# A change to a kernel

A Trainium2 kernel in Tile for eight cores. Each change is traced through the code before it is run; then its result is given, and at the end why.

## The kernel

This version passes the check below.

~~~python
from concourse import mybir
import concourse.bass as bass
from concourse.libnrt import PhysicalAddress, get_dma_mask_from_physical, logical_to_physical_core_id
from concourse.masks import make_identity, make_upper_triangular
F32 = mybir.dt.float32
BF = mybir.dt.bfloat16
I16 = mybir.dt.int16
I32 = mybir.dt.int32
A = mybir.ActivationFunctionType
ALU = mybir.AluOpType
AX = mybir.AxisListType
ET = mybir.EngineType
GROUPS = [list(range(8))]
N_CHUNK = 4
CH = 512
DA_BUFS = 11
COUNTS = [6, 9, 9, 8]
PM_BUFS = 3
def input_shard_spec():
    q = ("core_b", "hbm")
    return {
        "L0_attn_x": ("core_a", q, None),
        "L0_attn_dt_projs_weight": (q, None),
        "L0_attn_dt_projs_bias": (q,),
        "L0_attn_A_logs": (q, None),
        "L0_attn_Ds": (q,),
    }
def kernel(tc, ins, outs):
    nc = tc.nc
    v, s, g, pe, sy = nc.vector, nc.scalar, nc.gpsimd, nc.tensor, nc.sync
    x_d = ins["L0_attn_x"]
    out = outs[0]
    pid = nc.partition_id()
    b4 = (pid // 4) * 4
    q4 = (pid % 4) * 4
    yd = nc.dram_tensor("y_all", [2048, 8, 64], BF)
    scr = nc.dram_tensor("scratch", [2, 64], BF)
    xs = nc.dram_tensor("x_sorted", [2048, 128], BF)
    bcd = nc.dram_tensor("bc_rows", [N_CHUNK, 32, CH], BF)
    pd = nc.dram_tensor("p_rows", [8, 512], BF)
    with (
        tc.tile_pool(name="const", bufs=1) as cp,
        tc.tile_pool(name="head", bufs=1) as hp,
        tc.tile_pool(name="wts", bufs=3) as wp,
        tc.tile_pool(name="big", bufs=2) as bp,
        tc.tile_pool(name="work", bufs=3) as kp,
        tc.tile_pool(name="ps", bufs=1, space=bass.MemoryType.PSUM) as ps,
        tc.tile_pool(name="ph", bufs=4, space=bass.MemoryType.PSUM) as ph,
        tc.tile_pool(name="pa", bufs=1, space=bass.MemoryType.PSUM) as pa,
    ):
        every = cp.tile([128, 4, 8, 256], BF, name="every")
        rec_o = hp.tile([128, 8, 4, 8], BF, name="rec_o")
        rec_u = bp.tile([128, 8, 4, 64], BF, name="rec_u", tag="pm", bufs=PM_BUFS)
        rec_d = bp.tile([128, 8, 4, 64], BF, name="rec_d", tag="pm", bufs=PM_BUFS)
        with tc.collective(replica_groups=GROUPS,
                           shared_outs=[rec_o[:], rec_u[:], rec_d[:], yd.ap()[:, :, :], every[:]],
                           sems=11) as cc, tc.manual_schedule():
            body(tc, nc, ins, out, cc, pid, b4, q4, yd, bcd, pd, scr, xs, cp, hp, wp, bp, kp, ps, ph, pa,
                 every, rec_o, rec_u, rec_d)
def body(tc, nc, ins, out, cc, pid, b4, q4, yd, bcd, pd, scr, xs, cp, hp, wp, bp, kp, ps, ph, pa,
         every, rec_o, rec_u, rec_d):
    v, s, g, pe, sy = nc.vector, nc.scalar, nc.gpsimd, nc.tensor, nc.sync
    x_d = ins["L0_attn_x"]
    wsm = hp.tile([128, 256], BF, name="wsm")
    x_sb = cp.tile([128, 4, 256], BF, name="x_sb")
    wg = hp.tile([128, 2, 8], BF, name="wg")
    dtw = hp.tile([64, 128], BF, name="dtw")
    alog = hp.tile([128, 8], BF, name="alog")
    dtb16 = hp.tile([128, 1], BF, name="dtb16")
    ds16 = hp.tile([64, 1], BF, name="ds16")
    v.memset(dtw[:], 0.0)
    xv = x_d[0].rearrange("(j p) d -> p j d", p=128)
    sy.dma_start(out=x_sb[:, 0:2], in_=xv[:, 0:2])
    s.dma_start(out=wsm[0:64, :], in_=ins["L0_attn_x_proj_weight"][:, :])
    sy.dma_start(out=x_sb[:, 2:4], in_=xv[:, 2:4])
    s.dma_start(out=wsm[64:72, :], in_=ins["L0_attn_means"][:, :])
    s.dma_start(out=wsm[72:88, :], in_=ins["L0_attn_prompt_weight"][:, :])
    s.preload_act_table_set("natural_log_exp_and_others")
    sy.dma_start(out=wg[:], in_=ins["L0_ffn_w_gate"].rearrange("(k p) e -> p k e", p=128))
    wts = {}
    def load_w(e):
        w1 = wp.tile([128, 2, 512], BF, name="w1", tag="w1")
        w3 = wp.tile([128, 2, 512], BF, name="w3", tag="w3")
        w2 = wp.tile([128, 4, 256], BF, name="w2", tag="w2")
        sy.dma_start(out=w1[:], in_=ins["L0_ffn_w1"][e].rearrange("(k p) h -> p k h", p=128))
        sy.dma_start(out=w3[:], in_=ins["L0_ffn_w3"][e].rearrange("(k p) h -> p k h", p=128))
        sy.dma_start(out=w2[:], in_=ins["L0_ffn_w2"][e].rearrange("(k p) d -> p k d", p=128))
        wts[e] = (w1, w3, w2)
    sy.dma_start(out=dtw[:, 64:96], in_=ins["L0_attn_dt_projs_weight"][:, :])
    for h in range(2):
        sy.dma_start(out=alog[64 * h : 64 * h + 64, :], in_=ins["L0_attn_A_logs"][:, 8 * h : 8 * h + 8])
        sy.dma_start(out=dtb16[64 * h : 64 * h + 64, :], in_=ins["L0_attn_dt_projs_bias"][:].unsqueeze(1))
    sy.dma_start(out=ds16[:], in_=ins["L0_attn_Ds"][:].unsqueeze(1))
    ident = cp.tile([128, 128], BF, name="ident")
    make_identity(nc, ident[:])
    ones = hp.tile([128, 128], BF, name="ones")
    v.memset(ones[:], 1.0)
    eps = hp.tile([128, 1], F32, name="eps")
    v.memset(eps[:], 1e-5)
    ones_f = hp.tile([128, 128], F32, name="ones_f")
    v.memset(ones_f[:], 1.0)
    dmat = cp.tile([128, 64], BF, name="dmat")
    v.memset(dmat[:], 0.0)
    desc = hp.tile([128, 8], F32, name="desc")
    g.iota(out=desc[:], pattern=[[-1, 8]], base=8, channel_multiplier=0, allow_small_or_imprecise_dtypes=True)
    ranks = hp.tile([128, 8], F32, name="ranks")
    g.iota(out=ranks[:], pattern=[[1, 8]], base=0, channel_multiplier=0, allow_small_or_imprecise_dtypes=True)
    upper = hp.tile([128, 128], BF, name="upper")
    make_upper_triangular(nc, upper[:], val=1.0, diag=False)
    iota = cp.tile([128, 2048], I16, name="iota")
    g.iota(out=iota[:], pattern=[[1, 2048]], base=0, channel_multiplier=0)
    s2 = cp.tile([128, 64], BF, name="s2")
    g.tensor_tensor(out=s2[:], in0=ident[:, 0:64], in1=ident[:, 64:128], op=ALU.add)
    lu = cp.tile([128, 2, 64], BF, name="lu")
    for h in range(2):
        g.tensor_copy(out=lu[:, h], in_=ident[:, 0:64])
    selp = cp.tile([8, 128], BF, name="selp")
    g.tensor_copy(out=selp[:], in_=ident[0:8, 0:1].broadcast_to([8, 128]))
    wall = cp.tile([128, 2, 96], BF, name="wall")
    tps = []
    for k in range(2):
        tp = ph.tile([128, 128], BF, name="tp", tag="h")
        pe.transpose(tp[:, 0:88], wsm[0:88, 128 * k : 128 * k + 128], ident[0:88, 0:88])
        tps.append(tp)
    xT = hp.tile([128, 2, 512], BF, name="xT")
    txs = [ph.tile([128, 512], BF, name="tx", tag="h") for k in range(2)]
    for j in range(4):
        for k in range(2):
            pe.transpose(txs[k][:, 128 * j : 128 * j + 128], x_sb[:, j, 128 * k : 128 * k + 128], ident[:])
    for k in range(2):
        v.tensor_copy(out=wall[:, k, 0:88], in_=tps[k][:, 0:88])
    v.tensor_copy(out=wall[:, :, 88:96], in_=wg[:])
    for k in range(2):
        s.copy(out=xT[:, k], in_=txs[k][:])
    st = hp.tile([128, 4, 6], F32, name="st")
    mv = hp.tile([128, 4, 2], F32, name="mv")
    for j in range(2):
        v.bn_stats(out=st[:, j], in_=x_sb[:, j])
    msq = hp.tile([128, 2, 8], F32, name="msq")
    v.tensor_tensor(out=msq[:], in0=wall[:, :, 64:72], in1=wall[:, :, 64:72], op=ALU.mult)
    for j in range(2, 4):
        v.bn_stats(out=st[:, j], in_=x_sb[:, j])
    sums = ph.tile([128, 128], F32, name="sums", tag="h")
    for k in range(2):
        pe.matmul(sums[:, 0:96], ones[:], wall[:, k], start=(k == 0), stop=(k == 1))
    nrm = ph.tile([128, 128], F32, name="nrm", tag="h")
    for k in range(2):
        pe.matmul(nrm[:, 0:8], ones_f[:], msq[:, k], start=(k == 0), stop=(k == 1))
    gp = ps.tile([128, 4, 96], F32, name="gp", tag="pp")
    for j in range(4):
        for k in range(2):
            pe.matmul(gp[:, j], xT[:, k, 128 * j : 128 * j + 128], wall[:, k], start=(k == 0), stop=(k == 1))
    invn = hp.tile([128, 8], F32, name="invn")
    v.tensor_scalar(out=invn[:], in0=nrm[:, 0:8], scalar1=1e-24, scalar2=None, op0=ALU.max)
    s.activation(out=invn[:], in_=invn[:], func=A.Ln)
    s.activation(out=invn[:], in_=invn[:], func=A.Exp, scale=-0.5)
    for j in range(4):
        v.bn_aggr(out=mv[:, j], in_=st[:, j])
    sums_sb = hp.tile([128, 96], F32, name="sums_sb")
    v.tensor_copy(out=sums_sb[:], in_=sums[:, 0:96])
    nmean = hp.tile([128, 4], F32, name="nmean")
    v.tensor_scalar(out=nmean[:], in0=mv[:, :, 0], scalar1=-1.0, scalar2=None, op0=ALU.mult)
    rstd = hp.tile([128, 4], F32, name="rstd")
    s.activation(out=rstd[:], in_=mv[:, :, 1], func=A.Ln, bias=eps[:])
    s.activation(out=rstd[:], in_=rstd[:], func=A.Exp, scale=-0.5)
    sinv = hp.tile([128, 8], F32, name="sinv")
    v.tensor_tensor(out=sinv[:], in0=sums_sb[:, 64:72], in1=invn[:], op=ALU.mult)
    B48 = [128, 4, 8]
    def bc8(ap):
        return ap.unsqueeze(2).broadcast_to(B48)
    def bc4(ap):
        return ap.unsqueeze(1).broadcast_to(B48)
    sc0 = hp.tile(B48, F32, name="sc0")
    v.tensor_tensor(out=sc0[:], in0=bc8(nmean[:]), in1=bc4(sinv[:]), op=ALU.mult)
    def first_argmax(val, onehot, name):
        mx = hp.tile([128, 4], F32, name=name + "_mx")
        v.tensor_reduce(out=mx[:], in_=val, axis=AX.X, op=ALU.max)
        eq = hp.tile(B48, F32, name=name + "_eq")
        v.tensor_tensor(out=eq[:], in0=val, in1=bc8(mx[:]), op=ALU.is_ge)
        v.tensor_tensor(out=eq[:], in0=eq[:], in1=bc4(desc[:]), op=ALU.mult)
        m2 = hp.tile([128, 4], F32, name=name + "_m2")
        v.tensor_reduce(out=m2[:], in_=eq[:], axis=AX.X, op=ALU.max)
        v.tensor_tensor(out=onehot, in0=eq[:], in1=bc8(m2[:]), op=ALU.is_equal)
        return mx
    sc = hp.tile(B48, F32, name="sc")
    v.tensor_tensor(out=sc[:], in0=gp[:, :, 64:72], in1=bc4(invn[:]), op=ALU.mult)
    v.tensor_tensor(out=sc[:], in0=sc[:], in1=sc0[:], op=ALU.add)
    oh = hp.tile(B48, BF, name="oh")
    first_argmax(sc[:], oh[:], "bk")
    so, su, sd = cc.sems[0:3]
    ko = cc.remote_dma_broadcast_einops(rec_o[:], oh[:], remote_sem=so, repeat="R p j k -> S p R j k")
    pay_u = bp.tile([128, 8, 4, 64], BF, name="pay_u", tag="pm", bufs=PM_BUFS)
    xn = hp.tile([128, 4, 256], BF, name="xn")
    for j in range(4):
        v.tensor_scalar(out=xn[:, j], in0=x_sb[:, j], scalar1=nmean[:, j : j + 1], scalar2=rstd[:, j : j + 1],
                        op0=ALU.add, op1=ALU.mult)
    xn_v = xn[:].rearrange("p j (q c) -> p q j c", q=4)
    v.tensor_copy(out=pay_u[:, 0:4], in_=xn_v)
    nmr = hp.tile([128, 4], F32, name="nmr")
    g.tensor_tensor(out=nmr[:], in0=nmean[:], in1=rstd[:], op=ALU.mult)
    f = hp.tile([128, 4, 96], F32, name="f")
    for j in range(4):
        g.tensor_scalar(out=f[:, j], in0=sums_sb[:], scalar1=nmr[:, j : j + 1], scalar2=None, op0=ALU.mult)
    g.tensor_copy(out=pay_u[:, 4:8], in_=xn_v)
    ku = cc.remote_dma_broadcast_einops(
        rec_u[:].rearrange("p r j c -> p r (j c)"),
        pay_u[:].rearrange("p r j c -> p (r j c)"),
        remote_sem=su, rearrange="R p (S f) -> S p R f")
    cps = ph.tile([128, 128], F32, name="cps", tag="h")
    for k in range(2):
        pe.matmul(cps[0:8, 0:16], wall[:, k, 64:72], wall[:, k, 72:88], start=(k == 0), stop=(k == 1))
    cprm = hp.tile([8, 16], BF, name="cprm")
    s.copy(out=cprm[:], in_=cps[0:8, 0:16])
    to = ph.tile([128, 512], BF, name="to", tag="h")
    for j in range(4):
        pe.transpose(to[0:8, 128 * j : 128 * j + 128], oh[:, j], ident[:])
    ohT = hp.tile([8, 512], BF, name="ohT")
    s.copy(out=ohT[:], in_=to[0:8, :])
    prm = ph.tile([128, 4, 16], F32, name="prm", tag="h")
    xnT = cp.tile([128, 2, 512], BF, name="xnT")
    tns = []
    tn = ph.tile([128, 512], BF, name="tn", tag="h")
    for j in range(4):
        pe.transpose(tn[:, 128 * j : 128 * j + 128], xn[:, j, 0:128], ident[:])
    s.copy(out=xnT[:, 0], in_=tn[:])
    for j in range(4):
        pe.matmul(prm[:, j], ohT[:, 128 * j : 128 * j + 128], cprm[:], start=True, stop=True)
    tn = ph.tile([128, 512], BF, name="tn", tag="h")
    for j in range(4):
        pe.transpose(tn[:, 128 * j : 128 * j + 128], xn[:, j, 128:256], ident[:])
    s.copy(out=xnT[:, 1], in_=tn[:])
    pay_d = hp.tile([128, 4, 64], BF, name="pay_d")
    for j in range(4):
        v.scalar_tensor_tensor(out=f[:, j], in0=gp[:, j], scalar=rstd[:, j : j + 1], in1=f[:, j],
                               op0=ALU.mult, op1=ALU.add)
    v.tensor_copy(out=pay_d[:, :, 0:48], in_=f[:, :, 0:48])
    v.tensor_tensor(out=pay_d[:, :, 48:64], in0=f[:, :, 48:64], in1=prm[:], op=ALU.add)
    kd = cc.remote_dma_broadcast_einops(rec_d[:], pay_d[:], remote_sem=sd, repeat="R p j c -> S p R j c")
    sy.dma_start(out=scr.ap()[0:1, :], in_=pay_d[0:1, 0, :])
    for e in range(3):
        load_w(e)
    lg = f[:, :, 88:96]
    pms, pps, feats, bcs, deltas, dus, das, hhs, hcs, yps, zps, zas = ({} for _ in range(12))
    PG = 4
    def build_p(cs, t):
        w = CH * len(cs)
        grp = 2048 // w
        if t % grp == 0:
            pms[cs, t // grp] = bp.tile([128, grp, w], BF, name="pm", tag="pm", bufs=PM_BUFS)
        v.tensor_scalar(out=pms[cs, t // grp][:, t % grp], in0=iota[:, CH * cs[0] : CH * cs[0] + w],
                        scalar1=pos[:, t : t + 1], scalar2=None, op0=ALU.is_equal)
    def permute(cs, t):
        grp = 2048 // (CH * len(cs))
        for i, c in enumerate(cs):
            if t == 0:
                pool, tag = (ps, "pp") if i == 0 else (ph, "h")
                pps[c] = pool.tile([128, CH], F32, name="pp", tag=tag)
            pe.matmul(pps[c][:], feat_t[:, t], pms[cs, t // grp][:, t % grp, CH * i : CH * i + CH],
                      start=(t == 0), stop=(t == 15))
    def feature(c):
        if c > 0:
            pps[c] = ps.tile([128, CH], BF, name="pp", tag="pp")
            for i in range(4):
                pe.transpose(pps[c][:, 128 * i : 128 * i + 128], xsr[:, 4 * (c - 1) + i], ident[:])
        feats[c] = bp.tile([128, CH], BF, name="feat", tag="feat", bufs=N_CHUNK)
        s.copy(out=feats[c][:], in_=pps[c][:])
        sy.dma_start(out=bcd.ap()[c], in_=feats[c][96:128, :])
    def load_bc(c):
        for half in range(2):
            for o, nm in ((0, "bb"), (16, "cb")):
                t = bp.tile([128, PG, CH], BF, name=nm, tag=nm, bufs=4)
                for h in range(2):
                    r0 = o + 8 * h + PG * half
                    sy.dma_start(out=t[64 * h : 64 * h + 64],
                                 in_=bcd.ap()[c, r0 : r0 + PG, :].unsqueeze(0).broadcast_to([64, PG, CH]))
                bcs[c, nm, half] = t
    zrs = {}
    def softplus_a(c):
        zp = ps.tile([128, CH], F32, name="zp", tag="pp")
        pe.matmul(zp[:], ldelta[:].rearrange("p h d -> p (h d)"), feats[c][:], start=True, stop=True)
        zas[c] = kp.tile([128, CH], F32, name="za", tag="za", bufs=4)
        v.tensor_scalar(out=zas[c][:], in0=zp[:], scalar1=dtb[:], scalar2=20.0, op0=ALU.add, op1=ALU.min)
        zrs[c] = kp.tile([128, CH], F32, name="zr", tag="zr", bufs=3)
        v.tensor_scalar(out=zrs[c][:], in0=zp[:], scalar1=dtbm[:], scalar2=0.0, op0=ALU.add, op1=ALU.max)
    def softplus_act(c):
        s.activation(out=zas[c][:], in_=zas[c][:], func=A.Exp)
        s.activation(out=zas[c][:], in_=zas[c][:], func=A.Ln, bias=1.0)
    def softplus_b(c):
        deltas[c] = zas[c]
        v.tensor_tensor(out=deltas[c][:], in0=zas[c][:], in1=zrs[c][:], op=ALU.add)
        up = ps.tile([128, CH], F32, name="up", tag="pp")
        pe.matmul(up[:], lu[:].rearrange("p h d -> p (h d)"), feats[c][:], start=True, stop=True)
        dus[c] = bp.tile([128, CH], BF, name="du", tag="du", bufs=N_CHUNK)
        v.tensor_tensor(out=dus[c][:], in0=deltas[c][:], in1=up[:], op=ALU.mult)
    def expo(c, n):
        das[c, n] = kp.tile([128, CH], F32, name="da", tag="da", bufs=DA_BUFS)
        s.activation(out=das[c, n][:], in_=deltas[c][:], func=A.Exp, scale=aneg[:, n : n + 1])
    dbs = {}
    def bmul(c, half):
        dbs[c, half] = kp.tile([128, PG, CH], BF, name="db", tag="db", bufs=1)
        v.tensor_tensor(out=dbs[c, half][:], in0=dus[c][:].unsqueeze(1).broadcast_to([128, PG, CH]),
                        in1=bcs[c, "bb", half][:], op=ALU.mult)
    def scan(c, n):
        half, i = divmod(n, PG)
        if i == 0:
            hhs[c, half] = bp.tile([128, PG, CH], BF, name="hh", tag="hh", bufs=3)
        v.tensor_tensor_scan(out=hhs[c, half][:, i], data0=das[c, n][:], data1=dbs[c, half][:, i],
                             initial=0.0 if c == 0 else hhs[c - 1, half][:, i, CH - 1 : CH],
                             op0=ALU.mult, op1=ALU.add)
    def cmul(c, half, lo=0, hi=PG):
        if lo == 0:
            hcs[c, half] = kp.tile([128, PG, CH], BF, name="hc", tag="hc", bufs=1)
        v.tensor_tensor(out=hcs[c, half][:, lo:hi], in0=hhs[c, half][:, lo:hi], in1=bcs[c, "cb", half][:, lo:hi],
                        op=ALU.mult)
    def reduce_n(c, n):
        if n == 0:
            yps[c] = ps.tile([128, 4, 64], F32, name="yp", tag="yp")
            for t in range(4):
                pe.matmul(yps[c][:, t], feats[c][:, 128 * t : 128 * t + 128], dmat[:], start=(t == 0), stop=False,
                          skip_group_check=True)
        for t in range(4):
            pe.matmul(yps[c][:, t], hcs[c, n // PG][:, n % PG, 128 * t : 128 * t + 128], s2[:], start=False,
                      stop=(n == 7), skip_group_check=True)
    y_sems = []
    def send_y(c):
        ysb = kp.tile([128, 4, 64], BF, name="ysb", tag="ysb", bufs=2)
        s.copy(out=ysb[:], in_=yps[c][:])
        inc = cc.remote_dma_broadcast_einops(
            yd.ap()[CH * c : CH * c + CH].rearrange("(t p) r d -> p t r d", p=128), ysb[:], remote_sem=cc.sems[3 + c],
            repeat="R p t d -> S p t R d", exact_deps=True)
        y_sems.append((cc.sems[3 + c], inc))
    yacc = [pa.tile([128, 2, 256], F32, name=f"yacc{i}") for i in range(2)]
    xps, h13, ggs = {}, {}, {}
    def make_xp(e, src=None):
        xps[e] = kp.tile([128, 2, 512], BF, name="xp", tag="xp", bufs=2)
        for k in range(2):
            if src is None:
                g.tensor_tensor(out=xps[e][:, k], in0=xnT[:, k], in1=pb[:, e], op=ALU.mult)
            else:
                v.tensor_tensor(out=xps[e][:, k], in0=xnT[:, k], in1=src, op=ALU.mult)
    def ffn_in(e, m):
        w1, w3, _ = wts[e]
        h3 = ph.tile([128, 512], F32, name="h3", tag="h")
        for k in range(2):
            pe.matmul(h3[:], w3[:, k, 128 * m : 128 * m + 128], xps[e][:, k], start=(k == 0), stop=(k == 1))
        h1 = ph.tile([128, 512], F32, name="h1", tag="h")
        for k in range(2):
            pe.matmul(h1[:], w1[:, k, 128 * m : 128 * m + 128], xnT[:, k], start=(k == 0), stop=(k == 1))
        h13[e, m] = h1, h3
    h3cs = {}
    def ffn_copy(e, m):
        h3cs[e, m] = kp.tile([128, 512], BF, name="h3c", tag="h3c", bufs=4)
        s.copy(out=h3cs[e, m][:], in_=h13[e, m][1][:])
    def ffn_silu(e, m):
        g1 = kp.tile([128, 512], BF, name="g1", tag="g1", bufs=3)
        s.activation(out=g1[:], in_=h13[e, m][0][:], func=A.Silu)
        ggs[e, m] = kp.tile([128, 512], BF, name="gg", tag="gg")
        g.tensor_tensor(out=ggs[e, m][:], in0=g1[:], in1=h3cs[e, m][:], op=ALU.mult)
    def ffn_out(e, m):
        for j in range(4):
            pe.matmul(yacc[j // 2][:, j % 2], ggs[e, m][:, 128 * j : 128 * j + 128], wts[e][2][:, m],
                      start=(e == 0 and m == 0 and j % 2 == 0), stop=(e == 7 and m == 3),
                      skip_group_check=True)
    def warm(k):
        wt = ph.tile([128, 512], F32, name="wt", tag="h")
        for _ in range(k):
            pe.matmul(wt[:], ident[:], xnT[:, 0], start=True, stop=True)
    warm(3)
    oh1 = hp.tile(B48, F32, name="oh1")
    m1 = first_argmax(lg, oh1[:], "g1")
    cc.wait_inc(so, ko, acquire=[rec_o[:]])
    oh16 = hp.tile([128, 8, 16], BF, name="oh16")
    v.tensor_copy(out=oh16[:].rearrange("p k (r j) -> p r j k", r=4), in_=rec_o[:, bass.ds(b4, 4)])
    oh_f = oh16[:].rearrange("p k t -> p (k t)")
    tot = ph.tile([128, 128], F32, name="tot", tag="h")
    pe.matmul(tot[:], ones[:], oh_f, start=True, stop=True)
    cnt = ph.tile([128, 128], F32, name="cnt", tag="h")
    pe.matmul(cnt[:], upper[:], oh_f, start=True, stop=True)
    warm(6)
    base = hp.tile([128, 128], F32, name="base")
    v.tensor_tensor_scan(out=base[:], data0=ones_f[:], data1=tot[:], initial=0.0, op0=ALU.mult, op1=ALU.add)
    v.tensor_tensor(out=base[:], in0=base[:], in1=tot[:], op=ALU.subtract)
    v.tensor_tensor(out=base[:], in0=base[:], in1=cnt[:], op=ALU.add)
    v.tensor_tensor(out=base[:], in0=base[:], in1=oh_f, op=ALU.mult)
    pos = cp.tile([128, 16], F32, name="pos")
    v.tensor_reduce(out=pos[:], in_=base[:].rearrange("p (k t) -> p t k", k=8), axis=AX.X, op=ALU.add)
    idx16 = cp.tile([128, 16], I32, name="idx16")
    v.tensor_copy(out=idx16[:], in_=pos[:])
    feat_t = cp.tile([128, 16, 128], BF, name="feat_t")
    fv = feat_t[:].rearrange("p (r j) c -> p r j c", r=4)
    cc.wait_inc(sd, kd, acquire=[rec_d[:]])
    v.tensor_copy(out=fv[:, :, :, 64:128], in_=rec_d[:, bass.ds(b4, 4)])
    cc.wait_inc(su, ku, acquire=[rec_u[:]])
    v.tensor_copy(out=fv[:, :, :, 0:64], in_=rec_u[:, bass.ds(b4, 4)])
    ldelta = cp.tile([128, 2, 64], BF, name="ldelta")
    tp = ph.tile([128, 128], BF, name="tp", tag="h")
    pe.transpose(tp[:, 0:64], dtw[:, :], ident[0:64, 0:64])
    for h in range(2):
        s.copy(out=ldelta[:, h], in_=tp[:, 0:64])
    dtb = cp.tile([128, 1], F32, name="dtb")
    g.tensor_copy(out=dtb[:], in_=dtb16[:])
    dtbm = cp.tile([128, 1], F32, name="dtbm")
    g.tensor_scalar(out=dtbm[:], in0=dtb[:], scalar1=-20.0, scalar2=None, op0=ALU.add)
    aneg = cp.tile([128, 8], F32, name="aneg")
    dsf = hp.tile([64, 1], F32, name="dsf")
    g.tensor_copy(out=dsf[:], in_=ds16[:])
    g.tensor_scalar(out=dmat[0:64, :], in0=ident[0:64, 0:64], scalar1=dsf[:], scalar2=None, op0=ALU.mult)
    scatters = []
    for t in range(16):
        i = g.indirect_dma_start(out=xs.ap(), out_offset=bass.IndirectOffsetOnAxis(ap=idx16[:, t : t + 1], axis=0),
                                 in_=feat_t[:, t], in_offset=None)
        for o in scatters:
            tc.declare_no_dep(i.ins, o, reason="positions are distinct, so the rows are disjoint")
        scatters.append(i.ins)
    for t in range(16):
        build_p((0,), t)
        permute((0,), t)
    s.activation(out=aneg[:], in_=alog[:], func=A.Exp)
    s.mul(out=aneg[:], in_=aneg[:], mul=-1.0)
    feature(0)
    load_bc(0)
    softplus_a(0)
    softplus_act(0)
    lg2 = hp.tile(B48, F32, name="lg2")
    v.scalar_tensor_tensor(out=lg2[:], in0=oh1[:], scalar=-1e30, in1=lg, op0=ALU.mult, op1=ALU.add)
    oh2 = hp.tile(B48, F32, name="oh2")
    m2 = first_argmax(lg2[:], oh2[:], "g2")
    ex = hp.tile([128, 4], F32, name="ex")
    v.tensor_tensor(out=ex[:], in0=m2[:], in1=m1[:], op=ALU.subtract)
    s.activation(out=ex[:], in_=ex[:], func=A.Exp)
    softplus_b(0)
    for n in range(8):
        expo(0, n)
        if n == 3:
            p1 = hp.tile([128, 4], F32, name="p1")
            v.tensor_scalar(out=p1[:], in0=ex[:], scalar1=1.0, scalar2=None, op0=ALU.add)
            v.reciprocal(out=p1[:], in_=p1[:])
            p2 = hp.tile([128, 4], F32, name="p2")
            v.tensor_tensor(out=p2[:], in0=ex[:], in1=p1[:], op=ALU.mult)
            v.tensor_tensor(out=oh1[:], in0=oh1[:], in1=bc8(p1[:]), op=ALU.mult)
            v.tensor_tensor(out=oh2[:], in0=oh2[:], in1=bc8(p2[:]), op=ALU.mult)
            pg = hp.tile(B48, BF, name="pg")
            v.tensor_tensor(out=pg[:], in0=oh1[:], in1=oh2[:], op=ALU.add)
            tg = ph.tile([128, 512], BF, name="tg", tag="h")
            for j in range(4):
                pe.transpose(tg[0:8, 128 * j : 128 * j + 128], pg[:, j], ident[:])
            pT = hp.tile([8, 512], BF, name="pT")
            s.copy(out=pT[:], in_=tg[0:8, :])
            sy.dma_start(out=pd.ap()[:, :], in_=pT[:])
            pbc = ph.tile([128, 512], F32, name="pbc", tag="h")
            pe.matmul(pbc[:], selp[:], pT[:], start=True, stop=True)
    pb = cp.tile([128, 8, 512], BF, name="pb")
    sy.dma_start(out=pb[:, 1:3], in_=pd.ap()[1:3, :].unsqueeze(0).broadcast_to([128, 2, 512]))
    sy.dma_start(out=pb[:, 3:8], in_=pd.ap()[3:8, :].unsqueeze(0).broadcast_to([128, 5, 512]))
    xsr = cp.tile([128, 12, 128], BF, name="xsr")
    for c in range(1, N_CHUNK):
        sy.dma_start(out=xsr[:, 4 * c - 4 : 4 * c],
                     in_=xs.ap()[CH * c : CH * c + CH].rearrange("(t p) c -> p t c", p=128))
    make_xp(1)
    units = [(e, m) for e in range(8) for m in range(4)]
    counts = COUNTS
    for c in range(N_CHUNK):
        us = units[sum(counts[:c]) : sum(counts[: c + 1])]
        def finish(i):
            ffn_out(*us[i])
            e, m = us[i]
            if m == 3:
                if e + 3 < 8:
                    load_w(e + 3)
                if e + 2 < 8:
                    make_xp(e + 2)
        def unit(i):
            ffn_silu(*us[i])
            if 1 <= i and i + 2 < len(us):
                ffn_copy(*us[i + 2])
            if i + 3 < len(us):
                ffn_in(*us[i + 3])
            if i > 0:
                finish(i - 1)
            if i + 1 == len(us):
                finish(i)
        bmul(c, 0)
        if c > 0:
            cmul(c - 1, 1)
            for n in range(4, 8):
                reduce_n(c - 1, n)
        else:
            make_xp(0, pbc[:])
        ffn_in(*us[0])
        ffn_in(*us[1])
        if c > 0:
            s.preload_act_table_set("natural_log_exp_and_others")
            for n in range(8):
                expo(c, n)
                if n in (2, 4, 6):
                    ffn_copy(*us[n // 2 - 1])
                if n == 4:
                    ffn_in(*us[2])
            send_y(c - 1)
        else:
            ffn_copy(*us[0])
            ffn_copy(*us[1])
            ffn_in(*us[2])
            ffn_copy(*us[2])
        done = 0
        def run(upto):
            nonlocal_done = run.done
            while run.done < min(upto, len(us)):
                unit(run.done)
                run.done += 1
        run.done = 0
        for n in range(8):
            if n == 4:
                bmul(c, 1)
            scan(c, n)
            if n == 4:
                cmul(c, 0)
                for k in range(4):
                    reduce_n(c, k)
            if c == 0:
                if 3 <= n < 6:
                    feature(n - 2)
                    softplus_a(n - 2)
                run(n - 1)
                if n == 4:
                    load_bc(1)
                if n == 7:
                    run(8)
                    s.preload_act_table_set("natural_log_exp_and_others")
                    for k in range(1, N_CHUNK):
                        softplus_act(k)
                    for k in range(1, N_CHUNK):
                        softplus_b(k)
            else:
                run(2 * (n - 1))
                if n == 4 and c + 1 < N_CHUNK:
                    load_bc(c + 1)
        run(len(us))
        if c + 1 == N_CHUNK:
            for k in range(2):
                cmul(c, 1, 2 * k, 2 * k + 2)
                for n in range(2 * k, 2 * k + 2):
                    reduce_n(c, PG + n)
    send_y(N_CHUNK - 1)
    bt = hp.tile([128, 1], F32, name="bt")
    v.tensor_copy(out=bt[:], in_=ranks[:, bass.ds(pid, 1)])
    v.tensor_scalar(out=bt[:], in0=bt[:], scalar1=4.0, scalar2=None, op0=ALU.is_ge)
    idx = cp.tile([128, 4], I32, name="idx")
    idf = hp.tile([128, 4], F32, name="idf")
    v.tensor_scalar(out=idf[:], in0=pos[:, bass.ds(q4, 4)], scalar1=2.0, scalar2=bt[:], op0=ALU.mult, op1=ALU.add)
    v.tensor_copy(out=idx[:], in_=idf[:])
    xfs = [kp.tile([128, 2, 256], F32, name="xf", tag="da", bufs=DA_BUFS) for _ in range(2)]
    for k in range(2):
        v.tensor_tensor(out=xfs[k][:], in0=x_sb[:, 2 * k : 2 * k + 2], in1=yacc[k][:], op=ALU.add)
    for sem, inc in y_sems:
        cc.wait_inc(sem, inc, acquire=[yd.ap()[:, :, :]])
    fin = hp.tile([128, 4, 256], BF, name="fin")
    yrows = yd.ap().rearrange("s (b q) d -> (s b) (q d)", b=2)
    for j in range(4):
        yg = kp.tile([128, 256], BF, name="yg", tag="yg", bufs=4)
        g.indirect_dma_start(out=yg[:], out_offset=None, in_=yrows,
                             in_offset=bass.IndirectOffsetOnAxis(ap=idx[:, j : j + 1], axis=0))
        v.tensor_tensor(out=fin[:, j], in0=xfs[j // 2][:, j % 2], in1=yg[:], op=ALU.add)
    ov = out.rearrange("b (q j p) d -> j p (b q) d", q=4, j=4, p=128)
    incs = [0] * 4
    for j in range(4):
        incs[j] += cc.remote_dma_broadcast_einops(every[:, j], fin[:, j], remote_sem=cc.sems[7 + j],
                                                  repeat="R p d -> S p R d")
    for j in range(4):
        cc.wait_inc(cc.sems[7 + j], incs[j], acquire=[every[:, j]])
        sy.dma_start(out=ov[j], in_=every[:, j])
~~~

## The check

Each version is built for the chip and then run in the instruction-level simulator with its race detector on. The run must end, and the outputs must be finite and agree with the reference within bounds. A version can fail by a data race, a semaphore race, a deadlock, NaN or inf, wrong values, a read of memory that it has not written, or a refusal by the build. The simulator fills memory that was never written with NaN and refuses most reads of bytes that still belong to an earlier tile. Tile gives a tile its slot at its first write; tiles of one tag take their slots in the order in which the code first writes them, while other ready work may be reordered; a deadlock over slots is found when the kernel is built. The race detector takes semaphore waits and drains, with what follows from them, as order. Queue order serves between TensorE's matmuls and transposes, except in the row-tile case below; on another engine it does not order a compute instruction's write after an earlier compute instruction's read, whatever the distance. It also counts as data races, when nothing orders them, two engines on one PSUM bank and 32-partition quadrant, reads included; two matmuls from different row tiles of one tiling mode into one bank and quadrant; and two Pool instructions in which different Q7 cores both read or both write the same 16 partitions, the cores being counted from each operand's start partition. A wait on an engine's compute instruction covers its earlier compute instructions. Most reads of SBUF or PSUM bytes last written under another tensor's name are refused, padding included.

## Change 1, to the kernel above

~~~diff
--- before.py
+++ after.py
@@ -49,6 +49,7 @@
         tc.tile_pool(name="pa", bufs=1, space=bass.MemoryType.PSUM) as pa,
     ):
         every = cp.tile([128, 4, 8, 256], BF, name="every")
+        nc.vector.memset(every[:], 0.0)
         rec_o = hp.tile([128, 8, 4, 8], BF, name="rec_o")
         rec_u = bp.tile([128, 8, 4, 64], BF, name="rec_u", tag="pm", bufs=PM_BUFS)
         rec_d = bp.tile([128, 8, 4, 64], BF, name="rec_d", tag="pm", bufs=PM_BUFS)
@@ -562,10 +563,17 @@
                              in_offset=bass.IndirectOffsetOnAxis(ap=idx[:, j : j + 1], axis=0))
         v.tensor_tensor(out=fin[:, j], in0=xfs[j // 2][:, j % 2], in1=yg[:], op=ALU.add)
     ov = out.rearrange("b (q j p) d -> j p (b q) d", q=4, j=4, p=128)
-    incs = [0] * 4
-    for j in range(4):
-        incs[j] += cc.remote_dma_broadcast_einops(every[:, j], fin[:, j], remote_sem=cc.sems[7 + j],
-                                                  repeat="R p d -> S p R d")
-    for j in range(4):
-        cc.wait_inc(cc.sems[7 + j], incs[j], acquire=[every[:, j]])
+    for arm in tc.SwitchCoreId([ET.Pool], n=256):
+        rank = arm.logical % 8
+        src_phys = arm.pa.phys
+        dst_phys = logical_to_physical_core_id(arm.logical - rank, arm.node_id_4, trn_type="TRN2")
+        dst = PhysicalAddress.from_phys(dst_phys)
+        mask = get_dma_mask_from_physical(src_phys, dst_phys)
+        for j in range(4):
+            cc.remote_dma(every[:, j, rank], fin[:, j], remote_sem=cc.sems[7 + j], pid=dst.pnc, routing_id=dst.rid,
+                          dma_engine_mask=mask)
+        if rank == 0:
+            for j in range(4):
+                cc.wait_inc(cc.sems[7 + j], 8 * bin(mask).count("1"), acquire=[every[:, j]])
+    for j in range(4):
         sy.dma_start(out=ov[j], in_=every[:, j])
~~~

### Trace

1. The hunks in order.
   - Hunk 1 adds `nc.vector.memset(every[:], 0.0)` before the `tc.collective` block. It covers all of `every`, [128, 4, 8, 256] BF, in the bufs=1 pool `const`.
   - Hunk 2a removes four `remote_dma_broadcast_einops` calls, which sent `fin[:, j]` to all eight cores, and the unconditional `cc.wait_inc(cc.sems[7 + j], incs[j], ...)`.
   - Hunk 2b adds a switch on the core id for Pool. Each arm issues four `cc.remote_dma(every[:, j, rank], fin[:, j], ...)` on semaphores 7..10.
   - Hunk 2c puts the four waits under `if rank == 0`.
   - Hunk 2d leaves `sy.dma_start(out=ov[j], in_=every[:, j])` outside the switch, so it runs on every core.

2. Is the memset legal? `every` is SBUF with 4·8·256 = 8192 bf16 elements per partition, or 16384 bytes. It is a VectorE write to SBUF, which is allowed. No bytes are added to any pool. `every` already had its own slot in `const`, and only its first write moves earlier.

3. Could the memset race with a peer's remote write? The memset is traced before the collective that lists `every[:]` in `shared_outs`. Remote writes to `every` come only after `fin`. `fin` needs `yg`, which is gathered after the waits on the `y_sems` of all peers. A peer's final send therefore follows this core's `send_y(3)`, which is itself far behind the memset on VectorE. Core 0's `oh`, on the same engine, is produced after the memset and is needed for that send. VectorE's queue is strict FIFO, and a wait on an engine's compute instruction covers its earlier compute instructions. The semaphore chain memset → later VectorE results → `send_y` on core 0 → the peer's `wait_inc` → the peer's `fin` → its remote write closes this question.

4. Operand shapes of the new send. `every[:, j, rank]` is [128, 256] and `fin[:, j]` is [128, 256], both BF.
   - For rank 0, j = 0 the destination starts at element 0 of the row.
   - For rank 3, j = 1 it starts at (1·8 + 3)·256 = 2816.
   - For rank 7, j = 3 it starts at (3·8 + 7)·256 = 7936 and ends at 8192, exactly the end of the tile.

   The 32 pieces are disjoint. Slot r of the 8-axis is the sender, as in the removed `"R p d -> S p R d"`. `ov` reads that axis as `(b q)` with q = 4, and `idf` uses `q4` from `pid % 4` and the batch from `b4`, so slot r = 4b + q holds the right rows.

5. Destination. `arm.logical - rank` is the first core of the group: logical 5 gives rank 5 and target 0, and logical 13 gives rank 5 and target 8. The names `PhysicalAddress`, `get_dma_mask_from_physical` and `logical_to_physical_core_id` are all imported at the top. There is no undefined name.

6. Semaphore counts. Core 0 expects `8 * bin(mask).count("1")` on each of sems 7..10, with its own mask from core 0 to core 0. The eight senders, rank 0 itself included, each add one transfer per j. The count matches if every sender's mask has the same number of engines. If a core-to-itself mask holds 16 engines, the wait is for 128. If the peers' masks had fewer bits, the total would fall short and core 0 would hang. The body of `get_dma_mask_from_physical` is left out, so this remains a risk and not a finding. Each j has its own semaphore, so transfers of different j cannot fill each other's counts.

7. Ordering of the read on core 0. The waits carry `acquire=[every[:, j]]` and precede the SP store in the trace. The store must also follow the switch on Pool, which Tile handles as a block. On core 0 the value 8·popcount, if the counts agree, means that all the data has landed, because each engine's increment is a strongly ordered write behind its data, as the Trainium skill's DMA page states. The core's own piece arrives by the same route. Core 0's store of `every[:, j]` therefore reads eight filled pieces.

8. The other cores, followed by hand.
   - Rank 1: the arm sends four pieces of `fin` to core 0 and skips the waits. Who has written rank 1's local `every`? `dst_phys` is always the rank-0 core, even for the sender's own piece, so nothing in the arm writes the local tile.
   - The only write is hunk 1's `memset(every[:], 0.0)`. Then `sy.dma_start(out=ov[0], in_=every[:, 0])` through `ov[3]` copies zeros into the full output.
   - Rank 4 and rank 7 do the same. The last trip, j = 3, also stores 8·256 zeros per partition.

9. Is that store a race or an unwritten read? The memset wrote all 8192 elements under the name `every`, and the store depends on it. No remote write targets cores 1..7. There is no NaN and no race, and the values are finite zeros.

10. Does anything else fill the output on ranks 1..7? `out` is written only through `ov`, and `ov` is stored only from `every`. In the removed code the broadcast placed all eight senders' pieces on all eight cores, so each core's `out` was complete. Now seven of the eight are entirely zero, while the true result is x plus the expert sum plus the scan output. No output sharding is printed, and `input_shard_spec` names inputs only. Whether the comparison takes core 0's copy alone is not in the printed lines. On those lines the output is replicated and each core owes the full one.

11. Neighbours and removed waits. The Pool queue before the switch holds the four gathers into `yg`. The new sends need `fin` from VectorE, and that dependency is tracked. Ranks 1..7 lose their waits on sems 7..10, but those semaphores receive nothing there. No wait on those cores can block, so no cycle arises.

12. Weighing. Certain on every schedule: cores 1..7 output zeros, which are finite and far outside the bounds if their output is compared. Possible only: a mismatch of mask counts that hangs core 0, or a builder objection to the switch under manual scheduling. Neither is supported by a printed line. The way to a pass is a check that looks at core 0 alone. The forecast is wrong values.

Verdict before the run: it gives wrong values (chance of passing: 30 in 100).

### Result

The version deadlocked.

~~~text
concourse.bass_interp.DeadlockException: Deadlock detected!
 Core 0 deadlocked waiting for Sem108 (collective_7_88), sem=96 is_ge 128 in instruction I-5734
 Core 0 deadlocked waiting for Sem97 (barrier_Pool_Activation_PE_DVE_SP_release), sem=0 is_ge 1 in instruction I-5328
~~~

## Trying a fix

Step 6 named this risk. Core 0 awaits 8·16 = 128 on collective_7_88 from its own mask and holds 96; Sem97's unreached barrier release likely follows. The peers' masks likely differ, perhaps 4·16 + 4·8. The wait has to sum the eight senders' masks, leaving their routes alone.

~~~diff
--- before.py
+++ after.py
@@ -574,6 +574,10 @@
                           dma_engine_mask=mask)
         if rank == 0:
+            total = 0
+            for r in range(8):
+                peer_phys = logical_to_physical_core_id(arm.logical + r, arm.node_id_4, trn_type="TRN2")
+                total += bin(get_dma_mask_from_physical(peer_phys, dst_phys)).count("1")
             for j in range(4):
-                cc.wait_inc(cc.sems[7 + j], 8 * bin(mask).count("1"), acquire=[every[:, j]])
+                cc.wait_inc(cc.sems[7 + j], total, acquire=[every[:, j]])
     for j in range(4):
         sy.dma_start(out=ov[j], in_=every[:, j])
~~~

Each sender picks its mask from its own physical id and core 0's, and the patched total adds exactly those eight popcounts, so core 0 should wait for 96 on each of sems 7 to 10. No space is added. The remaining risk is that the zeros which cores 1 to 7 store are compared, a fault that the deadlock would have hidden. A different counting rule in the helper is a smaller risk. Chance of passing: 66 in 100.

The patched version passed the check.

The pass bears out that the wait's count was the fault: summed over the senders' own masks it is reached. It does not print the masks, so "perhaps 4·16 + 4·8" stays a guess at a left-out body. The total of 96 for sems 8 to 10 follows from sem 7's 96, since each arm computes `mask` once and uses it for all four j. The patch cures the fault, since the store still waits for every sender's data, and gives up nothing. It was not run on a chip.

## Why change 1 failed

A sender adds to `cc.sems[7 + j]` one count per engine in its own mask, so the receiver owes the sum over the senders. The rule rests on the message and on the patched sum that passed. The Trainium skill's DMA page likewise says that each participating engine posts a +1, in its account of ordinary DMAs. By that rule a chip would likely hang on the same unreachable count (not run).

Before the change, `incs[j]` held what the broadcast call itself returned, so no mask entered the count.

The trace in hindsight. Step 6 reached the right place and asked whether the masks are equal, then left it as "a risk and not a finding". Step 12 ranked it below the zeros and said no printed line supports it. One does: `mask = get_dma_mask_from_physical(src_phys, dst_phys)` takes the source too and is evaluated in every arm, while the wait multiplies only core 0's own value. The DMA page also says that the choice of DMA engine fixes the set of links, a reason for masks to depend on the pair of cores. The body that gives the sizes is not printed.

Steps 8 and 9 read the zeros on cores 1 to 7 correctly, but step 10 assumed that each core owes a full output. The patched version keeps those zeros and passes, so this check does not fail on them.

Step 7 named `acquire=[every[:, j]]`, and that is what makes the store wait; the place of the waits in the trace alone would hold no engine. Step 11 missed that a dependent after the join waits for the largest announced count on cores 1 to 7 too, with the join padding their semaphores. Step 4 is wrong in a detail that decides nothing: the batch in `idf` comes from `bt`, which is made from `pid` through `ranks`, and not from `b4`.

To carry over. When a broadcast is replaced by `remote_dma` with a `dma_engine_mask` computed per source and destination, add up the increments sender by sender, and do not multiply the receiver's own mask by the number of senders.
